# A change to a kernel

A Trainium2 kernel in raw Bass. Each change is traced through the code before it is run; then its result is given, and at the end why.

## The inputs

The reference program's inputs, by name, type and shape:

~~~text
L0_attn_x: float32 [8, 512, 128]
L0_attn_ln1_w: float32 [128]
L0_attn_Wq: float32 [128, 128]
L0_attn_Wk: float32 [128, 128]
L0_attn_Wv: float32 [128, 128]
L0_attn_rel_bias: float32 [32, 16]
L0_attn_scale: float32 [16]
L0_attn_Wo: float32 [128, 128]
L0_attn_ln2_w: float32 [128]
L0_attn_W1: float32 [128, 512]
L0_attn_W2: float32 [512, 128]
L0_ffn_router_w: float32 [8, 128]
L0_ffn_gate_w: float32 [8, 352, 128]
L0_ffn_up_w: float32 [8, 352, 128]
L0_ffn_down_w: float32 [8, 128, 352]
~~~

## The kernel

This version passes the check below. Parts that the changes do not touch are left out, as marked.

~~~python
from contextlib import ExitStack
import numpy as np
import concourse.bass as bass
from concourse import mybir
ALU = mybir.AluOpType
ACT = mybir.ActivationFunctionType
AX = mybir.AxisListType.X
F32 = mybir.dt.float32
BF16 = mybir.dt.bfloat16
I32 = mybir.dt.int32
P = 128
NEG = -1.0e30
RING = 16
INNER = 8
COPIES = 16
ROWS = 72
UNITS = 5
GROUPS = 4
NU = UNITS * GROUPS
# ... lines 20 to 26 stand in the diff
ACT_AT = (dict(val=2, seed=1, xt=-6, qk0=-5, qk1=-2, out0=12, out1=1, rx=2, rexp=6, yt=4, ysq=12, zt=7, h0=8, h1=9, h2=10, h3=10, xb2=3, part0=4, half0=4, last0=6, part1=8, half1=9, last1=10, xar=-7, xa=1),
    dict(out1=0, rx=0, xb2=2, rexp=3, yt=4, zt=6, ysq=6, h0=6, h1=6, h2=7, h3=7, xa=3))
DVE_AT = (dict(norm0=-3, norm1=1, norm2=1, lg=2, top2=3, top2b=3, vsum=0, o0=1, o1=1, wo=4, ffn=13, astat=13, place=5, place2=6, tab0=6, tab1=6, tab2=9, ln=16, xstat=16, xb=19),
    dict(lg=1, top2=1, top2b=2, vsum=0, place=3, place2=3, tab0=4, tab1=17, tab2=21, o0=1, o1=2, wo=5, ffn=8, astat=9, ln=12, xstat=13, xb=15))
POOL_AT = (dict(far=9, yroot=11, aroot=14, xroot=19, sc0=5, sc1=10, sc2=13, sc3=17, sc4=22, sc5=22, sc6=23, sc7=23),
    dict(yroot=6, aroot=9, xroot=9, sc0=0, sc1=5, sc2=8, sc3=10, sc4=11, sc5=11, sc6=11, sc7=11))
WEIGHTS_AT = (14, 3)
FIRST = 24
EARLY = 40
TABLE_AT = 5
PADS_AT = 32
STEPS = 16
M1_USES = ("rx", "logits", "vsum", "o0", "o1", "yt", "wo", "zt", "h0", "h1", "h2", "h3", "ffn", "count")
ROUTE_USES = ("rx", "logits", "count")
def bucket_starts(buckets, max_distance):
    exact = buckets // 2
    d = np.arange(1, 4 * max_distance)
    big = exact + (np.log((d / exact).astype(np.float32)) / np.float32(np.log(max_distance / exact))
                   * (buckets - exact)).astype(np.int32)
    of = np.where(d < exact, d, np.minimum(big, buckets - 1))
    return [int(d[np.argmax(of >= r)]) for r in range(exact, buckets)]
def block_kernel(nc, x_d, ln1_d, wq_d, wk_d, wv_d, rel_d, scale_d, wo_d, ln2_d, w1_d, w2_d,
                 router_d, gate_d, up_d, down_d, out_d):
    NB, S, D = x_d.shape
    BUCKETS, H = rel_d.shape
    DH = D // H
    HID = w1_d.shape[1]
    E, I, _ = gate_d.shape
    T = S // P
    NT = NB * T
    NTOK = NB * S
    HC = HID // P
    IC = [(c * P, min(P, I - c * P)) for c in range((I + P - 1) // P)]
    REGION = NTOK + P
    DUMMY = E * REGION
    STILES = (2 * NTOK + E * (P - 1)) // P
    ROW = D + 2
    WEXP = 2 * I + len(IC) * P
# ... lines 65 to 71 stand in the diff
    cfar_d = nc.dram_tensor("cfar", [H, 1], F32)
    with ExitStack() as ctx:
        def sb(name, shape, dt=F32):
            return ctx.enter_context(nc.sbuf_tensor(name, shape, dt))
        def sem(name):
            return ctx.enter_context(nc.semaphore(name))
        X = sb("X", [P, NT, D])
        XA = sb("XA", [P, T, D])
        WALL0 = 22528
        arena = sb("arena", [P, WALL0 + E * WEXP])
        KS = arena[:, 0:4096].bitcast(BF16).rearrange("p (h t) -> p h t", h=H)
        QS = arena[:, 4096:8192].bitcast(BF16).rearrange("p (h t) -> p h t", h=H)
        TAB = arena[:, 8192:14336].rearrange("p (h c) -> p h c", h=H)
        V2 = [arena[:, at:at + 2048].rearrange("p (t c) -> p t c", t=T) for at in (WALL0, 14336)]
        V2F = [arena[:, at:at + 1024].rearrange("p (t c) -> p t c", t=2) for at in (WALL0 + 2048, 16384)]
        EB = [arena[:, 17408 + 1024 * u:17408 + 1024 * (u + 1)] for u in range(UNITS)]
        PP = arena[:, WALL0 + 3072:WALL0 + 4608].bitcast(BF16).rearrange("p (m c s) -> p m c s", m=2, c=3)
        QK = arena[:, WALL0 + 4608:WALL0 + 5632].rearrange("p (t c) -> p t c", t=T)
        SQ = arena[:, WALL0 + 5632:WALL0 + 6656].rearrange("p (t c) -> p t c", t=T)
        XAR = arena[:, WALL0 + 6656:WALL0 + 7168].rearrange("p (t c) -> p t c", t=T)
        XART = arena[:, WALL0 + 7168:WALL0 + 7680]
        WALL = arena[:, WALL0:WALL0 + E * WEXP]
        assert E * WEXP >= 7680
        WQKV = sb("WQKV", [P, 3 * D])
        WO = sb("WO", [P, D])
        W1 = sb("W1", [P, HID])
        W2 = sb("W2", [P, HC, D])
        RT = sb("RT", [P, E])
        LNW = sb("LNW", [P, 2])
        SCB = sb("SCB", [P, H])
        IDN = sb("IDN", [P, P])
# ... lines 103 to 116 left out
        RD = sb("RD", [P, T, H])
        YN = sb("YN", [P, T, D])
        YT = sb("YT", [P, S])
        Y = sb("Y", [P, T, D])
        VROW = sb("VROW", [1, D])
        ZT = sb("ZT", [P, S])
        H1T = sb("H1T", [P, HC, S])
        A = sb("A", [P, T, D])
        STP = sb("STP", [P, 2, T, 6])
        MVP = sb("MVP", [P, 2, T, 2])
        SSY = sb("SSY", [P, T])
        RZ = sb("RZ", [P, 4, T])
        NM = sb("NM", [P, 2, T])
        MH = sb("MH", [P, 2 * T])
        IDLE = sb("IDLE", [P, P])
        FEPS = sb("FEPS", [P, 1])
        FNW = sb("FNW", [P, 2, 2 * T])
        XBA = sb("XBA", [P, 2, T, 2, ROW])
        XB = [XBA[:, r] for r in range(2)]
        XBT = sb("XBT", [P, S])
        R = 2 * T
        LG = sb("LG", [P, R, E])
        LG2 = sb("LG2", [P, R, E])
        OH = sb("OH", [P, 2, R, E])
        EQ = sb("EQ", [P, R, E])
        REV = sb("REV", [P, R, E])
        MX = sb("MX", [P, 4, R])
        EX = sb("EX", [P, R, E + 1])
        MM = sb("MM", [P, R, E])
        TB = sb("TB", [P, E])
        POS = sb("POS", [P, R, E])
        PSEL = sb("PSEL", [P, 2, R, E])
        POSF = sb("POSF", [P, 2, R])
        IDX = [sb(f"IDX{r}", [P, 2, R], I32) for r in range(2)]
        PADX = sb("PADX", [P, ROW])
        PADI = sb("PADI", [P, E], I32)
        EROW = sb("EROW", [P, E])
        AE = sb("AE", [P, E + 1])
        NTE = sb("NTE", [P, E], I32)
        NTF = sb("NTF", [P, 4, E])
        SIO = sb("SIO", [P, STILES])
        SRF = sb("SRF", [P, 2, STILES])
        SRI = sb("SRI", [P, 2, STILES], I32)
        rows = EB[UNITS - 1][0:H, :]
        BR, CMR, RB = rows[:, 0:3 * P], rows[:, 3 * P:4 * P], rows[:, 4 * P:4 * P + BUCKETS]
        CMW = EB[UNITS - 1][:, 3 * P:4 * P]
        GM, SCP = rows[:, 5 * P:5 * P + 1], rows[:, 5 * P + 1:5 * P + 2]
        CF = sb("CF", [P, H])
        WRAW = OS[:, :, :].rearrange("p a b -> p (a b)")[:, 0:3 * D]
        W1R = OS[:, :, :].rearrange("p a b -> p (a b)")[:, 3 * D:3 * D + HID]
        SCM = sb("SCM", [P, 2, max(FIRST, EARLY - FIRST, STILES - EARLY), E])
        XGA = sb("XGA", [P, INNER * ROW])
        YSA = sb("YSA", [P, INNER * D])
        XGB = arena[:, 8192:8192 + (RING - INNER) * ROW]
        YSB = arena[:, 8192 + (RING - INNER) * ROW:8192 + (RING - INNER) * (ROW + D)]
        XG = [a[:, ROW * r:ROW * (r + 1)] for a, n in ((XGA, INNER), (XGB, RING - INNER)) for r in range(n)]
        YS = [a[:, D * r:D * (r + 1)] for a, n in ((YSA, INNER), (YSB, RING - INNER)) for r in range(n)]
        WSX = sb("WSX", [P, 3 * 512])
        WST = [a[:, 512 * k:512 * (k + 1)] for a, n in ((YSA, 2), (XGA, 2), (WSX, 3)) for k in range(n)]
        NST = len(WST)
        NIC = len(IC)
        CHUNKS = [(P, 0, P * (NIC - 1)), (IC[-1][1], P * (NIC - 1), P * NIC)]
        WSEL = [arena[:, 2 * I * r:2 * I * (r + 1)] for r in range(4)]
        MOE0 = 4 * 2 * I
        XGT = [arena[:, MOE0 + P * r:MOE0 + P * (r + 1)] for r in range(2)]
        SGB = [arena[:, MOE0 + 2 * P + NIC * P * r:MOE0 + 2 * P + NIC * P * (r + 1)] for r in range(2)]
        HTB = [arena[:, MOE0 + 2 * P + NIC * P * (2 + r):MOE0 + 2 * P + NIC * P * (3 + r)] for r in range(2)]
        assert MOE0 + 2 * P + 4 * NIC * P <= 8192
        SC = ctx.enter_context(nc.psum_tensor("SC", [P, 2, 1024], F32))
        CMB = SC[:, :, :].rearrange("p a b -> p (a b)").rearrange("p (h c) -> p h c", h=H)
        OA = ctx.enter_context(nc.psum_tensor("OA", [P, 512], F32))
        M0 = ctx.enter_context(nc.psum_tensor("M0", [P, 512], F32))
        M1S = [ctx.enter_context(nc.psum_tensor(f"M1{r}", [P, 512], F32)) for r in range(2)]
        x_in = [sem(f"x_in{i}") for i in range(4)]
        w_in = sem("w_in")
        rel_in = sem("rel_in")
        w2_in = sem("w2_in")
        const_rdy = sem("const_rdy")
        wq_rdy = sem("wq_rdy")
        bias_rows = sem("bias_rows")
        bias_dram = sem("bias_dram")
        bias_in = [sem("bias_in0"), sem("bias_in1")]
        cm_full = sem("cm_full")
        tab_raw = sem("tab_raw")
        tab_exp = sem("tab_exp")
        tab_rdy = sem("tab_rdy")
        v2_const = sem("v2_const")
        var_rdy = sem("var_rdy")
        rseed_rdy = sem("rseed_rdy")
        st_rdy = sem("st_rdy")
        xa_rdy = sem("xa_rdy")
        dve_step = sem("dve_step")
        pool_step = sem("pool_step")
        xar_rdy = sem("xar_rdy")
        m0_full, m0_free = sem("m0_full"), sem("m0_free")
        rest_full = sem("rest_full")
        nib_rdy = sem("nib_rdy")
        m1_full, m1_free = [sem("m1_full0"), sem("m1_full1")], [sem("m1_free0"), sem("m1_free1")]
        v2f_rdy = sem("v2f_rdy")
        ss_rdy = sem("ss_rdy")
        rs_rdy = sem("rs_rdy")
        seed_rdy = sem("seed_rdy")
        qk_norm = sem("qk_norm")
        part1_rdy = sem("part1_rdy")
        part2_rdy = sem("part2_rdy")
        parts_out = [sem("parts_out0"), sem("parts_out1")]
        kq_in = [sem("kq_in0"), sem("kq_in1")]
        kq_first = sem("kq_first")
        qk_done = sem("qk_done")
        exp_done = sem("exp_done")
        mul_dve, mul_pool = sem("mul_dve"), sem("mul_pool")
        pv_done = sem("pv_done")
        o_out = sem("o_out")
        yn_rdy = sem("yn_rdy")
        ssy_rdy = sem("ssy_rdy")
        yroot_rdy = sem("yroot_rdy")
        a_stat = sem("a_stat")
        a_rstd = sem("a_rstd")
        x1_stat = sem("x1_stat")
        x1_rstd = sem("x1_rstd")
        xb_rdy = sem("xb_rdy")
        xb2_rdy = sem("xb2_rdy")
        route_d = sem("route_d")
        route_e = sem("route_e")
        route_m = sem("route_m")
        route_w = sem("route_w")
        idx_rdy = sem("idx_rdy")
        dest_rdy = sem("dest_rdy")
        scattered = [sem("scattered0"), sem("scattered1")]
        dummy_out = sem("dummy_out")
        pad_rdy = sem("pad_rdy")
        pad_out = sem("pad_out")
        table_rdy = sem("table_rdy")
        stg_in = [sem(f"stg_in{i}") for i in range(NST)]
        wt_full, wt_free = sem("wt_full"), sem("wt_free")
        xg_in = [sem(f"xg_in{i}") for i in range(RING)]
        xt_full, xt_rdy = sem("xt_full"), sem("xt_rdy")
        wsel_rdy = sem("wsel_rdy")
        gate_full, up_full, sg_rdy, h_rdy = sem("gate_full"), sem("up_full"), sem("sg_rdy"), sem("h_rdy")
        y_full, ys_rdy = sem("y_full"), sem("ys_rdy")
        ys_out = [sem(f"ys_out{i}") for i in range(RING)]
        yt_in = [sem(f"yt_in{b}") for b in range(NB)]
        sum_full = sem("sum_full")
        f_stat, f_rstd, f_ln = sem("f_stat"), sem("f_rstd"), sem("f_ln")
        f_out = [sem("f_out0"), sem("f_out1")]
        f_seed, f_sum = sem("f_seed"), sem("f_sum")
        out_done = [sem("out_done0"), sem("out_done1")]
        assert EARLY * P <= 2 * (NTOK - 2 * S) - E * (P - 1)
        assert FIRST * P <= 2 * (NTOK - 4 * S) - E * (P - 1)
        block = ctx.enter_context(nc.Block())
        x_v = x_d.rearrange("b (i p) d -> p (b i) d", p=P)
        out_v = out_d.rearrange("b (i p) d -> p (b i) d", p=P)
        N_W, N_REL, N_W2 = 5, 3, 4
        HX = NT // 4
        HG = H // GROUPS
        USES0 = 6
        def uses(body):
            return sorted((k for k in M1_USES if (body % 2 and 3 <= body <= NB + 1 if k == "count" else
                                                  2 <= body <= NB + 1 if k in ROUTE_USES else 1 <= body <= NB)),
                          key=PE_AT[body >= NB].get)
        def use1(body, k):
            return sum(len(uses(c)) for c in range(body)) + uses(body).index(k)
        def bank1(body, k):
# ... lines 280 to 296 left out
        assert len(SUMS) == NB
# ... lines 298 to 310 left out
        assert HIGH * P // I * WEXP >= 4608
# ... lines 312 to 321 left out
        def copy_lot(copy, i):
            todo = []
            for j, blk in enumerate(lots[i]):
# ... lines 325 to 364 left out
        def weights_offset(eng, s):
            return eng.value_load(SRI[0:1, 1, s:s + 1], min_val=0, max_val=(E - 1) * WEXP)
        @block.sync
        def _(sp):
# ... lines 369 to 371 left out
            with nc.allow_non_contiguous_dma(reason="small vectors"):
                sp.dma_start(LNW[:, 0:1], ln1_d.rearrange("(h a) -> h a", a=1)).then_inc(w_in, 16)
                sp.dma_start(LNW[:, 1:2], ln2_d.rearrange("(h a) -> h a", a=1)).then_inc(w_in, 16)
                for n, w in enumerate((wq_d, wk_d, wv_d)):
                    sp.dma_start(WRAW[:, n * D:(n + 1) * D], w).then_inc(w_in, 16)
                sp.dma_start(RB[:, :], rel_d.rearrange("r h -> h r")).then_inc(rel_in, 16)
                sp.dma_start(SCP[:, :], scale_d.rearrange("(h a) -> h a", a=1)).then_inc(rel_in, 16)
                sp.dma_start(NWB[:, 0:H], bass.AP(scale_d.tensor, scale_d.offset, [[0, P], [1, H]])).then_inc(rel_in, 16)
                for i in range(1, 4):
                    load_x(i)
                sp.dma_start(W1R, w1_d).then_inc(w2_in, 16)
                sp.dma_start(W2[:, :, :], w2_d.rearrange("(c p) n -> p c n", p=P)).then_inc(w2_in, 16)
                sp.dma_start(RT[:, :], router_d.rearrange("e h -> h e")).then_inc(w2_in, 16)
                sp.dma_start(WO[:, :], wo_d).then_inc(w2_in, 16)
            sp.wait_ge(bias_rows, 1)
            with nc.allow_non_contiguous_dma(reason="broadcasts"):
                sp.dma_start(toe_d.ap()[:, :, 0:3 * P], BR.unsqueeze(1).broadcast_to([H, COPIES, 3 * P])).then_inc(bias_dram, 16)
                sp.dma_start(cfar_d.ap(), BR[:, 3 * P - 1:3 * P]).then_inc(bias_dram, 16)
                sp.wait_ge(bias_dram, 32)
                sp.dma_start(CF[:, :], bass.AP(cfar_d, 0, [[0, P], [1, H]])).then_inc(bias_in[0], 16)
            def load_bias(half):
                h0 = H // 2 * half
                for k in range(0, P, COPIES):
                    sp.dma_start(TAB[k:k + COPIES, h0:h0 + H // 2, P:3 * P],
                                 bass.AP(toe_d, P - k + h0 * PITCH * COPIES, [[PITCH - 1, COPIES], [PITCH * COPIES, H // 2], [1, 2 * P]])
                                 ).then_inc(bias_in[half], 16)
            load_bias(0)
            wrows = [w.rearrange("e i h -> (e i) h").rearrange("(n p) h -> p n h", p=P) for w in (gate_d, up_d)]
            def stage(i):
                if i >= NST:
                    sp.wait_ge(wt_full, i - NST + 1)
                kind, a, c = lots[i][0]
                k = len(lots[i])
                if kind == "gu":
                    dst = WST[i % NST][:, 0:P * k].rearrange("p (n h) -> p n h", h=P)
                    sp.dma_start(dst, wrows[a][:, c:c + k, :]).then_inc(stg_in[i % NST], 16)
                else:
                    sp.dma_start(WST[i % NST][:, 0:I], down_d[a]).then_inc(stg_in[i % NST], 16)
            def stack(b):
                r = b % 2
                if b == NB - 1:
                    for i in range(NHI):
                        stage(i)
                for m in range(2):
                    sp.wait_ge(m0_free, USES0 * b + 5 + m)
                    sp.dma_start(parts_d.ap()[r, m].rearrange("c p t -> p c t"), PP[:, m, :, :]).then_inc(parts_out[m], 16)
                def rows(h0, n, done):
                    at = 2 * r * 3 * P * S + h0 * S
                    sp.wait_ge(parts_out[0], 16 * (b + 1))
                    for c in range(3):
                        sp.dma_start(QS[24 * c:24 * c + 24, h0:h0 + n, :],
                                     bass.AP(parts_d, at + c * P * S, [[H * S, DH], [0, 3], [1, n * S]])
                                     ).then_inc(done, 16)
                    sp.wait_ge(parts_out[1], 16 * (b + 1))
                    for c in range(3):
                        sp.dma_start(KS[24 * c:24 * c + 24, h0:h0 + n, :],
                                     bass.AP(parts_d, at + 3 * P * S, [[H * S, DH], [P * S, 3], [1, n * S]])
                                     ).then_inc(done, 16)
                for half in range(2):
                    if b == NB - 1 and half:
                        for i in range(NHI, NHI + 4):
                            stage(i)
                    if b > 0:
                        sp.wait_ge(qk_done, NU * (b - 1) + NU // 2 * (half + 1))
                    if b == 0 and half == 0:
                        rows(0, HG, kq_first)
                        rows(HG, HG, kq_in[0])
                        load_bias(1)
                    else:
                        rows(2 * HG * half, 2 * HG, kq_in[half])
            stack(0)
            sp.wait_ge(const_rdy, 1)
            sp.dma_start(slots_d.ap()[DUMMY:DUMMY + P, :], PADX[:, :]).then_inc(dummy_out, 16)
            for b in range(1, NB):
                stack(b)
            for i in range(NHI + 4, NWT):
                stage(i)
            def load(s, r, it):
                row = sp.value_load(SRI[0:1, 0, s:s + 1], min_val=0, max_val=DUMMY)
                if s == INNER:
                    by_dve, by_pool = muls(NB - 1, GROUPS)
                    sp.wait_ge(mul_dve, by_dve)
                    sp.wait_ge(mul_pool, by_pool)
                if s >= RING:
                    sp.wait_ge(ys_out[r], 16 * it)
                sp.dma_start(XG[r][:, :], slots_d.ap()[bass.ds(row, P), :]).then_inc(xg_in[r], 16)
            sp.wait_ge(table_rdy, 1)
            sp.wait_ge(wt_full, NWT)
            for r in range(2):
                sp.wait_ge(scattered[r], 16 * (NT - 4 * T))
            for s in range(EARLY):
                if s == FIRST:
                    sp.wait_ge(table_rdy, 2)
                    for r in range(2):
                        sp.wait_ge(scattered[r], 16 * (NT - 2 * T))
                load(s, s % RING, s // RING)
                if s == PADS_AT:
                    sp.wait_ge(pad_rdy, 1)
                if PADS_AT <= s < PADS_AT + E:
                    row = sp.value_load(PADI[0:1, s - PADS_AT:s - PADS_AT + 1], min_val=0, max_val=DUMMY)
                    sp.dma_start(slots_d.ap()[bass.ds(row, P), :], PADX[:, :]).then_inc(pad_out, 16)
            sp.wait_ge(table_rdy, 3)
            for r in range(2):
                sp.wait_ge(scattered[r], 16 * NT)
            sp.wait_ge(pad_out, 16 * E)
            sp.wait_ge(dummy_out, 16)
            for s in range(EARLY, STILES):
# ... lines 479 to 485 stand in the diff
                store(sp, b)
            for r in range(2):
                sp.wait_ge(out_done[r], 16 * NB // 2)
        @block.tensor
        def _(pe):
            def take0(b, k):
                if USES0 * b + k > 0:
                    pe.wait_ge(m0_free, USES0 * b + k)
            def take1(body, k):
                if use1(body, k) > 1:
                    pe.wait_ge(free1(body, k), use1(body, k) // 2)
            def turn4(bank, src):
                for t in range(T):
                    mm = pe.transpose(bank[:, P * t:P * (t + 1)], src[:, t, :], IDN[:, :])
                return mm
            def keep_busy(n, bank=M1S[1]):
                for _ in range(n):
                    pe.matmul(bank[:, 0:2 * P], IDN[:, :], IDN[:, :].unsqueeze(1).broadcast_to([P, 2, P]), start=True, stop=True)
            def pre_xt(b):
                take0(b, 0)
                pe.wait_ge(xar_rdy, b + 1)
                turn4(M0, XAR).then_inc(m0_full, 1)
            def pre_qk(b, i):
                take0(b, 1 + i)
                if b == 0 and i == 0:
                    pe.wait_ge(wq_rdy, 1)
                for k in range(2):
                    t = 2 * i + k
                    mm = pe.matmul(M0[:, 2 * D * k:2 * D * (k + 1)], XART[:, P * t:P * (t + 1)], WQKV[:, 0:2 * D], start=True, stop=True)
                mm.then_inc(m0_full, 1)
            def pre_val(b):
                take0(b, 3)
                for t in range(T):
                    mm = pe.matmul(M0[:, D * t:D * (t + 1)], XART[:, P * t:P * (t + 1)], WQKV[:, 2 * D:3 * D], start=True, stop=True)
                mm.then_inc(m0_full, 1)
            def pre_turn(b, m):
                take0(b, 4 + m)
                pe.wait_ge(qk_norm, b + 1)
                for t in range(T):
                    mm = pe.matmul(M0[:, P * t:P * (t + 1)], QK[:, t, D * m:D * (m + 1)], IDN[:, :], is_transpose=True,
# ... lines 526 to 534 left out
            def peel(b, m, k):
                pe.wait_ge((part1_rdy, part2_rdy)[k], 2 * b + m + 1)
                if b == 0 and m == 0 and k == 0:
                    pe.wait_ge(nib_rdy, 1)
# ... lines 539 to 608 left out
            def on_m1(body, k):
# ... lines 610 to 619 left out
                elif k == "vsum":
                    mm = pe.matmul(M1[0:1, 0:P], XSUM[:, b:b + 1], WQKV[:, 2 * D:3 * D], start=True, stop=True)
# ... lines 622 to 641 left out
                elif k == "rx":
                    pe.wait_ge(xb_rdy, b + 1)
                    for t in range(T):
                        mm = pe.transpose(M1[:, P * t:P * (t + 1)], XB[b % 2][:, t, 0, 0:D], IDN[:, :])
# ... lines 646 to 658 left out
            def weights(i):
# ... lines 660 to 664 left out
                for j, (kind, a, c) in enumerate(lots[i]):
# ... lines 666 to 668 left out
            def xt(s, r, nload):
                pe.wait_ge(xg_in[r % RING], nload)
                pe.wait_ge(xt_rdy, s)
                pe.transpose(M0[:, 0:P], XG[r % RING][:, 0:D], IDN[:, :]).then_inc(xt_full, 1)
            def gu(s, r):
                pe.wait_ge(wsel_rdy, s + 1)
                if s + 1 == STILES:
                    pe.wait_ge(xt_rdy, s + 1)
                for m in range(2):
                    for c, (i0, n) in enumerate(IC):
# ... lines 679 to 681 left out
            def down(s, r, off):
# ... lines 683 to 685 left out
                for c, (i0, n) in enumerate(IC):
                    mm = pe.matmul(OA[:, 0:P], HTB[r % 2][0:n, P * c:P * (c + 1)],
                                   WALL[0:n, bass.ds(off + 2 * I + P * c, P)], start=c == 0, stop=c == NIC - 1)
# ... lines 689 to 691 left out
            def step(s, r, it):
                if s + 1 < STILES:
                    xt(s + 1, r + 1, 16 * (it + 1 + (r + 1) // RING))
                if s < STILES:
# ... lines 696 to 698 left out
            def early(s):
                if s == 0:
# ... lines 701 to 704 left out
                    pe.transpose(M0[:, 0:P], XG[0][:, 0:D], IDN[:, :]).then_inc(xt_full, 1)
# ... lines 706 to 710 left out
            pe.wait_ge(const_rdy, 1)
# ... lines 712 to 769 left out
            for s in range(EARLY, STILES + 1):
# ... lines 771 to 778 left out
        def _(act):
# ... lines 780 to 863 left out
            def evac_y(s, r):
                act.wait_ge(y_full, s + 1)
                act.activation(YS[r % RING], OA[:, 0:P], ACT.Copy, scale=XG[r % RING][:, D:D + 1]).then_inc(ys_rdy, 1)
            def step(s, r):
                if s + 1 < STILES:
                    evac_x(s + 1, r + 1)
                if s < STILES:
# ... lines 871 to 897 left out
            for b in range(NB + 2):
                at = ACT_AT[b >= NB]
                for n in positions(b):
# ... lines 901 to 924 left out
                    for k, name in enumerate(("xt", "qk0", "qk1")):
# ... lines 926 to 945 left out
                    if b >= 2 and n == at["xb2"]:
                        act.wait_ge(xb_rdy, b - 1)
                        x2 = XB[b % 2]
                        act.activation(x2[:, :, 1, 0:D], x2[:, :, 0, 0:D], ACT.Copy).then_inc(xb2_rdy, 1)
# ... lines 950 to 956 left out
            for s in range(EARLY, STILES + 1):
# ... lines 958 to 984 left out
        def _(dve):
            steps = [0]
            def link(ins):
                steps[0] += 1
                ins.then_inc(dve_step, 1)
                dve.wait_ge(dve_step, steps[0])
# ... lines 991 to 1016 left out
            for m in range(2):
                new = WQKV[:, D * m:D * (m + 1)].rearrange("p (d a b j) -> p a b j d", a=2, b=2, j=4)
                old = WRAW[:, D * m:D * (m + 1)].rearrange("p (a j b d) -> p a b j d", a=2, b=2, j=4)
                for a in range(2):
                    dve.tensor_scalar(new[:, a], old[:, a], LNW[:, 0:1], None, ALU.mult)
            dve.tensor_scalar(WQKV[:, 2 * D:3 * D], WRAW[:, 2 * D:3 * D], LNW[:, 0:1], None, ALU.mult).then_inc(wq_rdy, 1)
# ... lines 1023 to 1128 left out
            def shares(b):
# ... lines 1130 to 1134 left out
                dve.tensor_copy(XBA[:, :, :, 0, D], w)
                dve.tensor_tensor(XBA[:, :, :, 1, D], w, EX[:, :, E].rearrange("p (r t) -> p r t", r=2), ALU.mult).then_inc(route_w, 1)
# ... lines 1137 to 1141 left out
                                       TB[:, :].unsqueeze(1).broadcast_to([P, R, E]), ALU.add))
                dve.tensor_tensor(TB[:, :], TB[:, :], M1[:, R * E:(R + 1) * E], ALU.add).then_inc(free1(b + 2, "count"), 1)
                link(dve.tensor_tensor(PSEL[:, :, :, :], OH[:, :, :, :], POS[:, :, :].unsqueeze(1).broadcast_to([P, 2, R, E]), ALU.mult))
                dve.wait_ge(*drained(b + 2, "count"))
                link(dve.tensor_reduce(POSF[:, :, :], PSEL[:, :, :, :], AX, ALU.add))
                if q >= 2:
                    for r in range(2):
                        dve.wait_ge(scattered[r], 16 * 2 * T * (q - 1))
                dve.tensor_copy(IDX[q % 2][:, :, :], POSF[:, :, :]).then_inc(idx_rdy, 1)
                dve.wait_ge(idx_rdy, q + 1)
            def expert_tiles(last):
                link(dve.tensor_tensor(NTF[:, 0, :], TB[:, :], EROW[:, :], ALU.subtract))
                link(dve.tensor_scalar(NTE[:, :], NTF[:, 0, :], float(P - 1) if last else 0.0, None, ALU.add))
                link(dve.tensor_scalar(NTE[:, :], NTE[:, :], 7, None, ALU.logical_shift_right))
                link(dve.tensor_copy(NTF[:, 0, :], NTE[:, :]))
                link(dve.tensor_tensor(NTF[:, 0, :], NTF[:, 0, :], AE[:, 0:E], ALU.subtract))
                dve.tensor_tensor_scan(NTF[:, 1, :], ONES[:, 0:E], NTF[:, 0, :], 0.0, ALU.mult, ALU.add)
                link(dve.tensor_tensor(NTF[:, 2, :], AE[:, 1:E + 1], AE[:, 0:E], ALU.subtract))
                link(dve.tensor_tensor(NTF[:, 2, :], NTF[:, 2, :], NTF[:, 0, :], ALU.subtract))
                dve.tensor_scalar(NTF[:, 3, 0:1], AE[:, 0:1], float(P), None, ALU.mult)
                link(dve.tensor_scalar(NTF[:, 2, :], NTF[:, 2, :], float(P), float(REGION), ALU.mult, ALU.add))
            def past_starts(n):
                sh = [P, n, E]
                past, up = SCM[:, 0, 0:n], SCM[:, 1, 0:n]
                link(dve.tensor_tensor(past, SIO[:, 0:n].unsqueeze(2).broadcast_to(sh),
                                       NTF[:, 1, :].unsqueeze(1).broadcast_to(sh), ALU.is_ge))
                link(dve.tensor_tensor(up, past, NTF[:, 2, :].unsqueeze(1).broadcast_to(sh), ALU.mult))
            def slot_table(s0, n):
                past, up = SCM[:, 0, 0:n], SCM[:, 1, 0:n]
                row, exp = SRF[:, 0, s0:s0 + n], SRF[:, 1, s0:s0 + n]
                dve.tensor_reduce(row, up, AX, ALU.add)
                link(dve.tensor_reduce(exp, past, AX, ALU.add))
                link(dve.scalar_tensor_tensor(row, SIO[:, 0:n], float(P), row, ALU.mult, ALU.add))
                link(dve.tensor_scalar(row, row, NTF[:, 3, 0:1], None, ALU.add))
                dve.tensor_scalar(SRI[:, 0, s0:s0 + n], row, float(DUMMY), None, ALU.min)
                dve.tensor_scalar(SRI[:, 1, s0:s0 + n], exp, float(E - 1), float(WEXP), ALU.min, ALU.mult).then_inc(table_rdy, 1)
            def used_tiles(n):
                link(dve.tensor_scalar(NTF[:, 1, :], NTF[:, 1, :], float(n), None, ALU.min))
                dve.tensor_tensor(AE[:, 0:1], AE[:, 0:1], NTF[:, 1, 0:1], ALU.add)
                link(dve.tensor_tensor(NTF[:, 0, 1:E], NTF[:, 1, 1:E], NTF[:, 1, 0:E - 1], ALU.subtract))
                link(dve.tensor_tensor(AE[:, 1:E], AE[:, 1:E], NTF[:, 0, 1:E], ALU.add))
            def hidden(s, r):
                dve.wait_ge(sg_rdy, s + 1)
                dve.wait_ge(up_full, s + 1)
                for k, c0, c1 in CHUNKS:
                    ins = dve.tensor_tensor(HTB[r % 2][0:k, c0:c1], SGB[r % 2][0:k, c0:c1], SC[0:k, r % 2, 512 + c0:512 + c1],
                                            ALU.mult)
                ins.then_inc(h_rdy, 1)
            def select(s):
                if s in (FIRST, EARLY):
                    dve.wait_ge(table_rdy, 2 if s == FIRST else 3)
                dve.tensor_copy(WSEL[s % 4], WALL[:, bass.ds(weights_offset(dve, s), 2 * I)]).then_inc(wsel_rdy, 1)
            def step(s, r):
                if s + 2 < STILES:
                    select(s + 2)
                hidden(s, r)
            dve.memset(AE[:, :], 0.0)
            x_moments(T, HX)
            dve.wait_ge(x_in[1], 16)
            x_moments(HX, 2 * HX)
            norm_sums(0)
            norm_roots(0)
            norm_apply(0)
            for i in range(2, 4):
                dve.wait_ge(x_in[i], 16)
                x_moments(HX * i, HX * (i + 1))
            x_variances(T, NT)
            x_roots(1, T, NT)
            def raw_table(half, cm):
# ... lines 1211 to 1222 left out
            dve.wait_ge(const_rdy, 1)
# ... lines 1224 to 1228 left out
            for b in range(NB + 2):
                at = DVE_AT[b >= NB]
                for n in positions(b):
# ... lines 1232 to 1269 left out
                    if b == NB + 1 and n == at["tab1"]:
                        past_starts(STILES - EARLY)
                    if b == NB + 1 and n == at["tab2"]:
                        slot_table(EARLY, STILES - EARLY)
                    if 1 <= b <= NB:
# ... lines 1275 to 1292 left out
                        if n == at["xb"]:
# ... lines 1294 to 1296 left out
                            for t in range(T):
                                last = dve.tensor_scalar(XB[c % 2][:, t, 0, 0:D], X[:, T * c + t, :], MVP[:, 1, t, 0:1],
# ... lines 1299 to 1307 left out
            for s in range(EARLY, STILES):
# ... lines 1309 to 1329 left out
            add_pair(NB - 1)
            moments(NB - 2)
            moments(NB - 1)
            residual(OUT_VECTOR[0])
            pair = slice(T * (NB - 2), T * NB)
            y, a, u = RSR[:, 0, pair], NWC[:, 0:2 * T], NWA[:, 0:2 * T]
            dve.wait_ge(f_stat, NB)
            link(dve.tensor_scalar(a, MV[:, pair, 1], LN_EPS, None, ALU.add))
            dve.wait_ge(f_seed, NB)
            link(dve.tensor_tensor(u, y, y, ALU.mult))
            link(dve.scalar_tensor_tensor(u, u, -0.5, a, ALU.mult, ALU.mult))
            link(dve.scalar_tensor_tensor(y, u, 1.5, y, ALU.add, ALU.mult))
            dve.scalar_tensor_tensor(NM0[:, 0, pair], MV[:, pair, 0], -1.0, y, ALU.mult, ALU.mult).then_inc(f_rstd, 1)
            for t in range(T):
                i = T * (NB - 1) + t
                last = dve.tensor_scalar(FY[NB - 1][:, 0, t, :], FY[NB - 1][:, 0, t, :], MV[:, i, 0:1], RSR[:, 0, i:i + 1],
                                         ALU.subtract, ALU.mult)
            link(last)
            x1 = X[:, T * (NB - 1):T * NB, :]
            dve.tensor_tensor(x1, x1, FY[NB - 1][:, 0], ALU.add).then_inc(f_out[0], 1)
            for b in OUT_VECTOR[2:]:
                residual(b)
        @block.gpsimd
        def _(pool):
            steps = [0]
            def link(ins):
                steps[0] += 1
                ins.then_inc(pool_step, 1)
                pool.wait_ge(pool_step, steps[0])
            pool.memset(IDN[:, :], 0.0)
            pool.memset(TRI[:, :], 1.0)
            pool.memset(ONES[:, :], 1.0)
            pool.memset(FEPS[:, :], LN_EPS)
            pool.memset(MH[:, :], -0.5)
            pool.memset(PADX[:, :], 0.0)
            pool.iota(EROW[:, :], pattern=[[REGION, E]], base=0, channel_multiplier=0, allow_small_or_imprecise_dtypes=True)
            pool.iota(REV[:, :, :], pattern=[[0, R], [-1, E]], base=E, channel_multiplier=0, allow_small_or_imprecise_dtypes=True)
            link(pool.iota(SIO[:, :], pattern=[[1, STILES]], base=0, channel_multiplier=0, allow_small_or_imprecise_dtypes=True))
            pool.affine_select(out=IDN[:, :], in_=IDN[:, :], compare_op=ALU.not_equal, fill=1.0, base=0,
                               pattern=[[-1, P]], channel_multiplier=1)
            pool.affine_select(out=TRI[:, :], in_=TRI[:, :], compare_op=ALU.is_gt, fill=0.0, base=0,
                               pattern=[[1, P]], channel_multiplier=-1)
# ... lines 1372 to 1378 stand in the diff
                pool.memset(v[:, :, :, 8:16], 1.0)
                pool.memset(v[:, :, :, 56:64], 1.0).then_inc(v2_const, 1)
            pool.wait_ge(v2_const, 2)
            def far_values(b):
                pool.wait_ge(m0_free, USES0 * b + 4)
                if b == 0:
                    pool.wait_ge(tab_exp, 1)
                if b >= 2:
                    pool.wait_ge(pv_done, 12 * (b - 1))
                for t in range(2):
                    last = pool.tensor_tensor(V2F[b % 2][:, t, :].rearrange("p (h s) -> p h s", h=H),
                                              V2[b % 2][:, t, :].rearrange("p (h s) -> p h s", h=H),
                                              CF[:, :].unsqueeze(2).broadcast_to([P, H, 32]), ALU.mult)
                last.then_inc(v2f_rdy, 1)
            def inv_root(k, src, scale, eps, done):
                link(pool.tensor_scalar(RZ[:, k, :], src, scale, eps, ALU.mult, ALU.add))
                pool.tensor_tensor(RZ[:, k, :], RZ[:, k, :], MH[:, 0:T], ALU.pow).then_inc(done, 1)
            def scatter(b, t):
                r = b % 2
                if t == 0:
                    pool.wait_ge(xb2_rdy, b + 1)
                    pool.wait_ge(xb_rdy, b + 1)
                    pool.iota(XB[r][:, :, :, D + 1].bitcast(I32), pattern=[[1, T], [T, 2]], base=2 * S * b,
                              channel_multiplier=2 * T).then_inc(dest_rdy, 1)
                    pool.wait_ge(dest_rdy, b + 1)
                    pool.wait_ge(idx_rdy, b // 2 + 1)
                    pool.wait_ge(route_w, b // 2 + 1)
                for k in range(2):
                    if b >= NB - 4:
                        pause()
                    pool.indirect_dma_start(out=slots_d.ap(), out_offset=bass.IndirectOffsetOnAxis(ap=IDX[b // 2 % 2][:, k, T * r + t:T * r + t + 1], axis=0),
                                            in_=XB[r][:, t, k, :], in_offset=None).then_inc(scattered[r], 16)
# ... lines 1411 to 1422 stand in the diff
            for b in range(NB + 2):
                at = POOL_AT[b >= NB]
                for n in positions(b):
                    g, u = divmod(n, UNITS)
                    if b < NB and (u == 3 or u == 1 and not takes(b, g)):
                        pool.wait_ge(exp_done, NU * b + n + 1)
                        if b == 0 and n == NU // 2 + 1:
                            pool.wait_ge(tab_rdy, 2)
                        if u == 1:
                            mul_first(pool, g, 1).then_inc(mul_pool, 1)
                        else:
                            for i in mul_mid(pool, g, 1):
                                i.then_inc(mul_pool, 1)
                    if 1 <= due(PRE["far"], b, n) < NB:
                        far_values(due(PRE["far"], b, n))
                    if 1 <= b <= NB:
                        c = b - 1
                        if n == at["yroot"]:
                            pool.wait_ge(ssy_rdy, c + 1)
                            inv_root(0, SSY[:, :], 1.0 / D, RMS_EPS, yroot_rdy)
                        if n == at["aroot"]:
                            pool.wait_ge(a_stat, c + 1)
                            inv_root(1, MVP[:, 0, :, 1], 1.0, LN_EPS, a_rstd)
                        if n == at["xroot"]:
                            pool.wait_ge(x1_stat, c + 1)
                            inv_root(2, MVP[:, 1, :, 1], 1.0, LN_EPS, x1_rstd)
                    for body in (b - 1, b):
                        if body % 2 and body >= 3:
                            for k in range(2 * T):
                                if n + NU * (b - body) == POOL_AT[body >= NB][f"sc{k}"]:
                                    scatter(body - 3 + k // T, k % T)
# ... lines 1454 to 1456 left out
            for s in range(EARLY - 1, STILES):
# ... lines 1458 to 1489 left out
def kernel(**inputs):
# ... lines 1491 to 1494 left out
    for name in _INS:
        a = np.ascontiguousarray(inputs[name])
        arrays[f"in_{name}"] = a
        args.append(nc.dram_tensor(f"in_{name}", a.shape, mybir.dt.from_np(a.dtype), kind="ExternalInput").ap())
    x = inputs['L0_attn_x']
    out = nc.dram_tensor("out", x.shape, mybir.dt.from_np(np.dtype(x.dtype)), kind="ExternalOutput")
# ... lines 1501 to 1503 left out
~~~

## The check

Each version is built for the chip and then run in the instruction-level simulator with its race detector on. The run must end, and the outputs must be finite and agree with the reference within bounds. A version can fail by a data race, a semaphore race, a deadlock, NaN or inf, wrong values, a read of memory that it has not written, or a refusal by the build. The simulator fills memory that was never written with NaN and refuses most reads of bytes that still belong to an earlier tile.

## Change 1, to the kernel above

~~~diff
--- before.py
+++ after.py
@@ -20,7 +20,6 @@
 LN_EPS = 1e-5
 RMS_EPS = 1e-6
 KQ_EPS = 1e-6
-NO_ROW = 1 << 20
 RSQRT_SEED = float(0x5F3759DF)
 PE_AT = (dict(val=1, turn0=4, turn1=8, xt=-5, qk0=-4, qk1=-2, rx=3, logits=4, vsum=1, o0=3, o1=3, yt=5, wo=6, zt=7, h0=8, h1=9, h2=10, h3=10, ffn_a=12, ffn=13, count=6, peel00=5, peel01=6, peel10=9, peel11=10),
     dict(rx=0, logits=1, vsum=0, count=3, o0=1, o1=2, yt=3, wo=5, zt=6, h0=7, h1=7, h2=7, h3=7, ffn_a=8, ffn=8))
@@ -65,7 +64,7 @@
     starts = bucket_starts(BUCKETS, 128)
     assert (S, D, DH, T, H) == (512, P, 8, 4, 16)
     slots_d = nc.dram_tensor("slots", [(E * REGION + P), ROW], F32)
-    ytok_d = nc.dram_tensor("ytok", [2 * NTOK, D], F32)
+    ytok_d = nc.dram_tensor("ytok", [2 * NTOK + P, D], F32)
     parts_d = nc.dram_tensor("parts", [2, 2, 3, P, S], BF16)
     PITCH = 3 * P + COPIES + 1
     toe_d = nc.dram_tensor("toe", [H, COPIES, PITCH], F32)
@@ -479,7 +478,7 @@
                 load(s, s % RING, s // RING)
             for r in range(RING):
                 sp.wait_ge(ys_out[r], 16 * len(range(r, STILES, RING)))
-            yt_v = ytok_d.ap().rearrange("(b p k t) d -> b p (k t d)", p=P, k=2, t=T)
+            yt_v = ytok_d.ap()[0:2 * NTOK, :].rearrange("(b p k t) d -> b p (k t d)", p=P, k=2, t=T)
             for b in range(NB):
                 sp.dma_start(FY[b].rearrange("p k t d -> p (k t d)"), yt_v[b]).then_inc(yt_in[b], 16)
             for b in (0, 1, 3, 2, 4, 7, 5, 6):
@@ -1372,7 +1371,7 @@
             link(pool.memset(NIB[:, :], 0.0))
             pool.affine_select(out=NIB[:, :], in_=NIB[:, :], compare_op=ALU.not_equal, fill=-1.0, base=0,
                                pattern=[[-1, P]], channel_multiplier=1).then_inc(nib_rdy, 1)
-            pool.iota(PADX[:, D + 1:D + 2].bitcast(I32), pattern=[[0, 1]], base=NO_ROW, channel_multiplier=0).then_inc(const_rdy, 1)
+            pool.iota(PADX[:, D + 1:D + 2].bitcast(I32), pattern=[[0, 1]], base=2 * NTOK, channel_multiplier=1).then_inc(const_rdy, 1)
             for r in range(2):
                 link(pool.memset(V2[r][:, :, :], 0.0))
                 v = V2[r].rearrange("p t (n s) -> p t n s", s=64)
@@ -1411,12 +1410,10 @@
             def pause():
                 link(pool.memset(IDLE[:, :], 0.0))
             def put(s, r):
-                pause()
                 pool.wait_ge(ys_rdy, s + 1)
                 pool.indirect_dma_start(out=ytok_d.ap(),
                                         out_offset=bass.IndirectOffsetOnAxis(ap=XG[r][:, D + 1:D + 2].bitcast(I32), axis=0),
-                                        in_=YS[r], in_offset=None, bounds_check=2 * NTOK - 1, oob_is_err=False
-                                        ).then_inc(ys_out[r], 16)
+                                        in_=YS[r], in_offset=None).then_inc(ys_out[r], 16)
             far_values(0)
             pool.wait_ge(tab_rdy, 1)
             PRE = POOL_AT[0]
~~~

### Trace

1. The diff, in order.
   - `NO_ROW` is deleted.
   - `ytok_d` grows from 2*NTOK to 2*NTOK + P rows.
   - `yt_v` is cut to `[0:2 * NTOK, :]`.
   - The iota into `PADX[:, D + 1]` takes base 2*NTOK and channel multiplier 1.
   - `put` loses `pause()`, `bounds_check` and `oob_is_err`.

2. Sizes. The store order `(0, 1, 3, 2, 4, 7, 5, 6)` gives NB = 8. With S = 512, NTOK is 4096 and 2*NTOK is 8192. `EARLY * P` = 5120 must not exceed 6144 - 127*E, and E = 8 gives 5128. `FIRST * P` = 3072 against 4096 - 1016 = 3080 also fits E = 8. With E = 8, STILES = (8192 + 1016) // 128 = 71.

3. Does `NO_ROW` have another reader? The printed lines use it only in the replaced iota. The unprinted ranges cannot be searched.

4. Is every index in bounds without the check? In `scatter`, the iota gives 1024*b + 8*p + t + 4*k. The first is 0, a middle one (b = 4, p = 64) is 4608, and the last is 7168 + 1016 + 7 = 8191. A pad row carries 8192 + p, at most 8319, and the tensor has 8320 rows. Inside one put, the tail of an expert's last tile holds PADX rows 0, 1, 2 and so on, so no index repeats within that DMA. The bounds close.

5. Can a put meet a row with no valid index? Early tiles hold floor counts of real rows. The later loads follow `sp.wait_ge(pad_out, 16 * E)` and `sp.wait_ge(dummy_out, 16)`. Pads cover 128 rows after each expert's end, and slots past the end clamp to DUMMY, filled from PADX. The iota that fills the pad index raises `const_rdy`, and sp waits for that before the dummy write. The column is written before it is read.

6. Does the final read still match? 8192 rows split as b = 8, p = 128, k = 2, t = 4, exactly. sp waits each `ys_out[r]` to its full count first: ring slot 0 serves 0, 16, 32, 48, 64, or 80; slot 15 serves four tiles, or 64. The extra 128 rows are never read, so their contents cannot change a value.

7. What goes with `pause()`? It issued one linked memset of IDLE and waited on its own `pool_step`. The count lives in `steps`, so later links stay consistent. The put still waits `ys_rdy` at s + 1. That increment comes from ACT's `evac_y`, after `y_full`, whose PE chain began at `xg_in`; YS and the index column are therefore ready. IDLE carries no data, and the put's operands are ordered through `ys_rdy`, so no data order that the put needs is lost.

8. Do two puts now write the same bytes? Formerly all pad indices were 1 << 20, above 8191, so `bounds_check=2 * NTOK - 1` kept them out of `ytok_d`. Now pad row 0 of every partial tile goes to row 8192. Two slots clamped to DUMMY each name all of 8192 to 8319. Eight experts can have eight partial tails, all among the 31 tiles 40 to 70.

9. Does anything order those puts? put(40) and put(56) share a ring slot: load(56) waits `ys_out[8]` at 16*3 = 48, which includes put(40). That orders a distance of 16. For put(44) and put(48), the slots are 12 and 0, and nothing in `put` waits on the other's `ys_out`. `ys_rdy` counts ACT's copies, not DMA completions. The final waits come after both. The Trainium skill's page "DMA: Bandwidth & Descriptors" says that two DMAs through one engine or queue are not ordered in their writes, and that only the completion semaphore orders them. Two partial tails four tiles apart therefore write row 8192 unordered.

10. Would the detector use actual rows? The passing code loads `slots_d` after `scattered` reaches only 16 * (NT - 4 * T), while later scatters into the same tensor may be in flight. Whole-tensor tracking would have objected to that. Rows actually addressed are consistent with it; so would be leaving indirect destinations out. The printed lines do not decide between these.

11. Weighing. Indices, shapes, initialisation and final values hold. The one fault found is write against write on rows 8192 to 8319 of `ytok_d`, by puts fewer than 16 tiles apart. The forecast is a DRAM data race; a pass remains possible if the detector does not compare those indirect writes, because the rows are scrap.

Verdict before the run: it fails with a data race (chance of passing: 45 in 100).

### Result

The version failed with a data race.

~~~text
RaceCondition: Single-core race (core 0)
WRITE(ytok) without proper synchronization with prior op WRITE(ytok) that updates ys_out10 to 48, but this WRITE only waited on ys_out10 >= 32. Both are SDMA packets (numbered per (queue, engine) ring, over the whole run, in the order their producers registered them): prior is packet #106 on SWDGE queue 0 (qPoolDynamic) engine 8; current is packet #109 on SWDGE queue 0 (qPoolDynamic) engine 8: same ring (engine 8), but no packet from #106 up to (not including) #109 carries DMB or WB, and a bit on the later packet itself orders nothing before it. Remedy: DMB or WB on the earlier packet (or one  [cut]
Prior Instruction I-12624 :  PL DMACopy out=[dt.float32@ytok_set:[[128, 8320], [1, 128]]] in=[dt.float32@arena_set+9488:[[31232, 128], [1, 128]], dt.int32@arena_set+8581:[[31232, 128], [1, 1]], R[Pool_last_index_12622]] queue=qPoolDynamic mode=Copy oob_is_err=True cce_op=AluOpType.bypass single_packet=False ant_dge_precooked=False  update:S[ys_out10]+=16
Current Instruction I-12636 :  PL DMACopy out=[dt.float32@ytok_set:[[128, 8320], [1, 128]]] in=[dt.float32@arena_set+9872:[[31232, 128], [1, 128]], dt.int32@arena_set+8971:[[31232, 128], [1, 1]], R[Pool_last_index_12634]] queue=qPoolDynamic mode=Copy oob_is_err=True cce_op=AluOpType.bypass single_packet=False ant_dge_precooked=False  update:S[ys_out13]+=16
~~~

## Trying a fix

Step 9 found it: prior put(42) raises `ys_out10` to 48, current put(45) updates `ys_out13`, and the `ys_out10 >= 32` already waited for covers only put(26). Repair: `put` must wait for its predecessor's completion, which orders partial tails and repeated DUMMY tiles alike.

~~~diff
--- before.py
+++ after.py
@@ -1411,4 +1411,6 @@
                 link(pool.memset(IDLE[:, :], 0.0))
             def put(s, r):
+                if s > EARLY:
+                    pool.wait_ge(ys_out[(s - 1) % RING], 16 * ((s - 1) // RING + 1))
                 pool.wait_ge(ys_rdy, s + 1)
                 pool.indirect_dma_start(out=ytok_d.ap(),
~~~

From put(41) on, each scrap write is issued after the previous put has landed, so the chain orders every pair; puts before 40 carry no pad rows. For put(43) the wait is `ys_out[10]` at 48, and the next increment there, put(58), follows it on Pool. No storage is added. The risk is the left-out callers: a put issued out of ascending order would deadlock. The printed `ys_rdy` count makes ascending order likely. Chance of passing: 88 in 100.

The patched version passed the check.

The pass confirms that waiting for the previous put orders the late writes. It cures the fault but over-orders: full tiles wait too, and the overlap among the 31 puts from 40 on is given up. In "covers only put(26)", the count 32 takes in put(10) as well. Ascending calls of `put` were a guess at left-out lines. The patched version was not run on a chip.

## Why change 1 failed

The rule, from the message and the Trainium skill's DMA page: sharing a queue, or even a ring, does not order a later write after an earlier one; a wait on the earlier DMA's completion does. Before the change, dropping the pad rows made the rule moot.

On a chip the overlapped rows are scrap: `yt_v` reads only `[0:2 * NTOK, :]`, and these are plain copies, so no output would change (not run).

The trace in hindsight. The forecast of failure was right, though at 45 in 100 only narrowly. Steps 8 and 9 decided it and hold. The recount agrees: 8320 rows, as the message's shape shows, and 71 tiles with E = 8; the arena row of 31232 leaves 8704 = 8·1088 for the experts, which fits. Step 10's doubt is settled in part: the detector follows indirect writes and does not trust queue order between two writes. The patched version passes with the puts up to 40 given no new wait on each other, so very likely the rows actually addressed are compared. Step 5's pad coverage rests on the unprinted lines that fill PADI, and step 3 could not search the left-out ranges.

To carry over. When a change replaces dropped out-of-bounds scatter indices with real scrap rows, check that DMAs in flight together never name the same scrap row: disjoint rows or a wait on the earlier DMA's completion semaphore keeps such writes apart, and this check flags an unordered overlap even if nobody reads the rows.
